# A change to a kernel

A Trainium2 kernel in Tile for eight cores. Each change is traced through the code before it is run; then its result is given, and at the end why.

## The inputs

From the reference program:

~~~python
kernel_name = 'mk_vit_tower_cls_d1_tok_img768_r4_7d6f1a'
~~~

The reference program's inputs, by name, type and shape, before any split over the cores:

~~~text
x: bfloat16 [16, 3, 96, 96]
cls_tok: bfloat16 [1, 1, 192]
L0_tok_ln_gamma: bfloat16 [3840]
L0_tok_ln_beta: bfloat16 [3840]
L0_tok_W: bfloat16 [3840, 192]
L0_tok_b: bfloat16 [192]
L0_attn_w_q: bfloat16 [192, 192]
L0_attn_b_q: bfloat16 [192]
L0_attn_w_k: bfloat16 [192, 192]
L0_attn_b_k: bfloat16 [192]
L0_attn_w_v: bfloat16 [192, 192]
L0_attn_b_v: bfloat16 [192]
L0_attn_w_o: bfloat16 [192, 192]
L0_attn_b_o: bfloat16 [192]
L0_attn_bias_table: bfloat16 [257, 12]
L0_ffn_router_w: bfloat16 [192, 8]
L0_ffn_w_gate: bfloat16 [8, 192, 192]
L0_ffn_w_up: bfloat16 [8, 192, 192]
L0_ffn_w_down: bfloat16 [8, 192, 192]
L0_ffn_ws_gate: bfloat16 [192, 768]
L0_ffn_ws_up: bfloat16 [192, 768]
L0_ffn_ws_down: bfloat16 [768, 192]
L0_ffn_sg_w: bfloat16 [192, 1]
L0_ffn_sg_b: bfloat16 [1]
~~~

## The kernel

This version passes the check below.

~~~python
import numpy as np
import ml_dtypes
from concourse import bass, mybir
from concourse.libnrt import ArmIdentity, get_dma_mask_from_physical
BF = mybir.dt.bfloat16
F16 = mybir.dt.float16
F32 = mybir.dt.float32
AF = mybir.ActivationFunctionType
ALU = mybir.AluOpType
AX = mybir.AxisListType
EPS = 1e-5
NT = 101
SLOT = {(0, -1): 0, (0, 0): 1, (0, 1): 2, (0, 2): 3, (-1, 0): 4, (-1, 1): 5, (1, 0): 6, (1, 1): 7}
def input_shard_spec():
    return {"x": (("core_a", "core_b", "hbm"), None, None, None)}
def _consts():
    c0 = np.zeros((36, 38))
    for b in range(2):
        for c in range(3):
            for i in range(6):
                p = b * 18 + c * 6 + i
                c0[p, c * 12 + b * 6 + i] = 1
                c0[p, 36] = i > 0
                c0[p, 37] = i < 5
    parts = {"ident": np.eye(128)}
    negblk = np.zeros((128, NT))
    j2bd = np.zeros((128, NT))
    j2 = np.zeros((128, 37))
    i2 = np.zeros((128, 37))
    for b in range(2):
        for q in range(37):
            for k in range(37):
                negblk[64 * b + q, 64 * b + k] = -1
            j2bd[64 * b + q, 64 * b + 36 - q] = 1
            j2[64 * b + q, 36 - q] = 1
            i2[64 * b + q, q] = 1
    parts["negblk"], parts["j2bd"], parts["j2"], parts["i2"] = negblk, j2bd, j2, i2
    up = np.zeros((128, 4))
    up[0, 1] = up[1, 2] = 1
    parts["up"] = up
    patch = np.zeros(128)
    for b in range(2):
        patch[64 * b + 1 : 64 * b + 37] = 1
    sele = np.zeros((8, 12, 128))
    for j in range(6):
        for c in range(2):
            for p in range(128):
                sele[(256 * j + 2 * p + c) // 192, 2 * j + c, p] = 1
    offs, cols, o = {}, [], 0
    for k, v in parts.items():
        offs[k] = (o, v.shape[1])
        cols.append(v)
        o += v.shape[1]
    b16 = lambda a: a.astype(ml_dtypes.bfloat16)
    cf = np.stack([np.where(patch > 0, EPS, 1.0), patch, 1 - patch], 1).astype(np.float32)[:NT]
    return b16(c0), b16(np.concatenate(cols, axis=1)), offs, cf, b16(sele.reshape(8, 1536))
def kernel(tc, ins, outs):
    nc = tc.nc
    V, S, G, T, SP = nc.vector, nc.scalar, nc.gpsimd, nc.tensor, nc.sync
    c0_np, cb_np, offs, cf_np, se_np = _consts()
    c0_d = nc.inline_tensor(c0_np)
    cb_d = nc.inline_tensor(cb_np)
    cf_d = nc.inline_tensor(cf_np)
    se_d = nc.inline_tensor(se_np)
    I = ins
    x = I["x"]
    phys = {a.logical: a for a in (ArmIdentity(n, n=128) for n in range(128))}
    with tc.sbuf_pool(name="sb", bufs=1) as sb, tc.psum_pool(name="ps", bufs=1) as ps, tc.manual_schedule():
        def st(shape, dt, name):
            return sb.tile(shape, dt, name=name)
        def pt(shape, bank, name, dt=F32):
            return ps.tile(shape, dt, name=name, tag=f"b{bank}")
        X = st([36, 1540], BF, "X")
        XH = st([36, 2, 96], BF, "XH")
        Xb = st([36, 6, 18, 16], BF, "Xb")
        Xl = st([36, 6, 16, 16], BF, "Xl")
        Xr = st([36, 6, 16, 16], BF, "Xr")
        C0 = st([36, 38], BF, "C0")
        CB = st([128, cb_np.shape[1]], BF, "CB")
        CF = st([NT, 3], F32, "CF")
        I16 = st([128, 128], F16, "I16")
        I32 = st([128, 128], F32, "I32")
        SELE = st([8, 12, 128], BF, "SELE")
        gam = st([128, 30], BF, "gam")
        bet = st([128, 30], BF, "bet")
        gp = st([128, 30], BF, "gp")
        gbt = st([128, 30, 4], BF, "gbt")
        W = st([128, 30, 192], BF, "W")
        Gt = st([128, 30, 128], F16, "Gt")
        raw = st([128, 24, 128], BF, "raw")
        Rb = st([2, 192], BF, "Rb")
        wn = {k: st([96, 2, 192], BF, "wn" + k) for k in "qkvo"}
        wT = {k: st([96, 2, 12, 32], BF, "wT" + k) for k in "qk"}
        wT.update({k: st([96, 2, 192], BF, "wT" + k) for k in "vo"})
        rowp = st([1, 2, 12, 32], BF, "rowp")
        rowd = st([1, 2, 192], BF, "rowd")
        ones = st([1, 128], BF, "ones")
        gap = st([1, 128], BF, "gap")
        den = st([1, 12, 17], BF, "den")
        zz = st([128, 512], BF, "zz")
        pw = st([128, 2], F32, "pw")
        junk = st([1, 1], F32, "junk")
        wg = {k: st([96, 2, 1536], BF, "w" + k) for k in ("g", "u")}
        wsg = {k: st([96, 2, 768], BF, "ws" + k) for k in ("g", "u")}
        wd = st([128, 6, 2, 192], BF, "wd")
        wsd = st([128, 3, 2, 192], BF, "wsd")
        rw = st([96, 2, 8], BF, "rw")
        sgw = st([96, 2], BF, "sgw")
        rw32 = st([96, 2, 9], F32, "rw32")
        sgb = st([1, 9], BF, "sgb")
        tab = st([NT, 37, 12], BF, "tab")
        H = st([128, 18, 128], BF, "H")
        every = st([NT, 8, 192], BF, "every")
        def C(name, p=128):
            o, n = offs[name]
            return CB[0:p, o : o + n]
        xr = x.rearrange("b c (i p) w -> (b c i) (p w)", p=16)
        Wr = I["L0_tok_W"].rearrange("(p k) d -> p k d", k=30)
        row = lambda name: I[name].rearrange("(o d) -> o d", o=1)
        half = lambda name: I[name].rearrange("(c p) d -> p c d", p=96)
        par = lambda name: I[name].rearrange("(p c) d -> p c d", c=2)
        pieces = [(0, 12), (12, 24), (24, 30)]
        V.memset(zz[:], 0.0)
        V.memset(X[:, 0:1], 0.0)
        V.memset(X[:, 1537:1540], 0.0)
        V.memset(XH[:], 0.0)
        V.memset(ones[:], 1.0)
        V.memset(gbt[:], 0.0)
        V.memset(Gt[:].rearrange("p k (b q) -> p (k b) q", b=2)[:, :, 37:64], 0.0)
        V.memset(Gt[:, :, 0::64], 0.0)
        V.memset(raw[:].rearrange("p k (b q) -> p (k b) q", b=2)[:, :, 37:64], 0.0)
        V.memset(raw[:, :, 0::64], 0.0)
        V.memset(raw[:, :, 101:102], 1.0)
        SP.dma_start(out=X[:, 1:1537], in_=xr)
        S.dma_start(out=C0[:], in_=c0_d[:, :])
        SP.dma_start(out=W[:, 0:12], in_=Wr[:, 0:12])
        S.dma_start(out=XH[1:36, 0], in_=xr[0:35, 1440:1536])
        S.dma_start(out=XH[0:35, 1], in_=xr[1:36, 0:96])
        S.dma_start(out=gam[:], in_=I["L0_tok_ln_gamma"].rearrange("(p k) -> p k", k=30))
        S.dma_start(out=bet[:], in_=I["L0_tok_ln_beta"].rearrange("(p k) -> p k", k=30))
        for a, b in pieces[1:]:
            SP.dma_start(out=W[:, a:b], in_=Wr[:, a:b])
        G.dma_start(out=CB[:], in_=cb_d[:, :])
        G.dma_start(out=CF[:], in_=cf_d[:, :])
        G.dma_start(out=Rb[0:1], in_=row("L0_tok_b"))
        G.dma_start(out=Rb[1:2], in_=I["cls_tok"].rearrange("a b d -> (a b) d"))
        G.memset(tab[:], 0.0)
        bt = I["L0_attn_bias_table"][92:129, :]
        for b in range(2):
            G.dma_start(out=tab[64 * b : 64 * b + 37], in_=bass.AP(bt.tensor, bt.offset, [[12, 37], [12, 37], [1, 12]]))
        for k in "qk":
            SP.dma_start(out=wn[k][:], in_=half("L0_attn_w_" + k))
        G.memset(rowp[:], 0.0)
        for n, k in enumerate("qk"):
            G.dma_start(out=rowp[0:1, n, :, 0:16], in_=I["L0_attn_b_" + k].rearrange("(o h d) -> o h d", o=1, d=16))
        for n, k in enumerate("vo"):
            G.dma_start(out=rowd[0:1, n], in_=row("L0_attn_b_" + k))
        for k in "vo":
            SP.dma_start(out=wn[k][:], in_=par("L0_attn_w_" + k))
        SP.dma_start(out=rw[:], in_=par("L0_ffn_router_w"))
        SP.dma_start(out=sgw[:], in_=I["L0_ffn_sg_w"].rearrange("(p c) e -> p (c e)", c=2))
        for k, n in (("g", "gate"), ("u", "up")):
            SP.dma_start(out=wsg[k][:], in_=par("L0_ffn_ws_" + n))
        for k, n in (("g", "gate"), ("u", "up")):
            for c in range(2):
                SP.dma_start(
                    out=wg[k][:, c].rearrange("p (e h) -> p e h", h=192),
                    in_=I["L0_ffn_w_" + n].rearrange("e (p c) h -> c p e h", c=2)[c],
                )
        SP.dma_start(out=SELE[:], in_=se_d.rearrange("p (c m) -> p c m", m=128))
        dn = lambda a: a.rearrange("(j p c) d -> p j (c d)", p=128, c=2)
        SP.dma_start(out=wsd[:].rearrange("p j c d -> p j (c d)"), in_=dn(I["L0_ffn_ws_down"]))
        SP.dma_start(out=wd[:].rearrange("p j c d -> p j (c d)"), in_=dn(I["L0_ffn_w_down"].rearrange("e h d -> (e h) d")))
        S.activation(junk[:], ones[0:1, 0:1], AF.Exp)
        def spin(bank, n, cols=512):
            t = pt([128, 512], bank, f"spin{bank}")
            for _ in range(n):
                T.matmul(t[:, 0:cols], lhsT=zz[:, 0:128], rhs=zz[:, 0:cols], start=True, stop=True)
        spin(6, 6)
        G.memset(pw[:, 0:1], -0.5)
        G.memset(pw[:, 1:2], 0.5)
        G.tensor_copy(I16[:], C("ident"))
        G.memset(sgb[:], 0.0)
        G.dma_start(out=sgb[:, 8:9], in_=row("L0_ffn_sg_b"))
        for k in "qk":
            G.memset(wT[k][:], 0.0)
        LT = st([NT, 4], F16, "LT")
        G.tensor_copy(LT[:, 2:3], CF[:, 2:3])
        win = lambda o: X[:, 1 + o : 1537 + o].rearrange("p (r j q) -> p j r q", r=16, q=16)
        V.tensor_copy(Xb[:, :, 1:17], win(0))
        V.tensor_copy(Xl[:], win(-1))
        V.memset(Xl[:, 0, :, 0:1], 0.0)
        V.tensor_copy(Xr[:], win(1))
        V.memset(Xr[:, 5, :, 15:16], 0.0)
        for n in range(2):
            V.tensor_scalar(Xb[:, :, 17 * n], XH[:, n].rearrange("p (j q) -> p j q", q=16), C0[:, 36 + n : 37 + n], None, op0=ALU.mult)
        for n in range(2):
            for s, d in ((1, 0), (0, 1), (2, 2)):
                V.tensor_copy(gp[:, 9 * n + 3 * d : 9 * n + 3 * d + 3], gam[:, 15 * n + 3 * s : 15 * n + 3 * s + 3])
        for s in (3, 4):
            V.tensor_copy(
                gp[:, 18 + 6 * (s - 3) : 24 + 6 * (s - 3)].rearrange("p (a c) -> p a c", c=3),
                gam[:].rearrange("p (a c) -> p a c", c=15)[:, :, 3 * s : 3 * s + 3],
            )
        V.tensor_copy(gbt[:, :, 0], gam[:])
        V.tensor_copy(gbt[:, :, 1], bet[:])
        Gp = pt([NT, NT + 1], 6, "Gp")
        P = pt([NT, 192], 4, "P")
        Rp = pt([3, 192], 5, "Rp")
        kk = [p2 * 15 + s * 3 + c for p2 in range(2) for s in (1, 0, 2) for c in range(3)]
        kk += [p2 * 15 + s * 3 + c for s in (3, 4) for p2 in range(2) for c in range(3)]
        banks = [(1, 2), (0, 3), (4, 5), (6, 7)]
        off_of = {v: k for k, v in SLOT.items()}
        gram = []
        def windows(n):
            t = pt([128, 2, 3, 72], n, f"T{n}")
            for m, slot in enumerate(banks[n]):
                dy, off = off_of[slot]
                for j in range(6):
                    if off == -1:
                        lw = Xl[:, j].rearrange("p r q -> p (r q)")[:, 0::2]
                    elif off == 2:
                        lw = Xr[:, j].rearrange("p r q -> p (r q)")[:, 1::2]
                    else:
                        lw = Xb[:, j, 1 + dy : 17 + dy].rearrange("p r q -> p (r q)")[:, off::2]
                    T.matmul(t[:, m].rearrange("p c (bi j) -> p (c bi) j", j=6)[:, :, j], lhsT=lw, rhs=C0[:, 0:36], start=True, stop=True)
            a, b = banks[n]
            for m, slot in enumerate(banks[n]):
                S.activation(
                    raw[:, 3 * slot : 3 * slot + 3].rearrange("p c (b q) -> p c b q", b=2)[:, :, :, 1:37],
                    t[:, m].rearrange("p c (b n) -> p c b n", b=2),
                    AF.Copy,
                )
        def stats(slot, first=False, last=False):
            for c in range(3):
                r = raw[:, 3 * slot + c]
                for rep in range(2 if slot in (1, 2) else 1):
                    T.matmul(Gp[:], lhsT=r[:, 0:NT], rhs=r[:, 0 : NT + 1], start=(first and c == 0 and rep == 0), stop=(last and c == 2))
        def gmul(k0, slots):
            n = 3 * slots[1] - 3 * slots[0]
            V.tensor_tensor(
                Gt[:, k0 : k0 + n].rearrange("p k (b q) -> p k b q", b=2)[:, :, :, 1:37],
                raw[:, 3 * slots[0] : 3 * slots[1]].rearrange("p k (b q) -> p k b q", b=2)[:, :, :, 1:37],
                gp[:, k0 : k0 + n].unsqueeze(2).unsqueeze(3).to_broadcast([128, n, 2, 36]),
                op=ALU.mult,
            )
        def embed(a, b):
            for n in range(a, b):
                T.matmul(P[:], lhsT=Gt[:, n, 0:NT], rhs=W[:, kk[n]], start=(n == 0), stop=False)
        def srows(n):
            for k in range(*pieces[n]):
                T.matmul(Rp[:], lhsT=gbt[:, k, 0:3], rhs=W[:, k], start=(k == 0), stop=False)
        windows(0)
        windows(1)
        gmul(0, (0, 3))
        gmul(9, (1, 4))
        stats(1, first=True)
        stats(2)
        windows(2)
        gmul(18, (4, 6))
        windows(3)
        gmul(24, (6, 8))
        stats(0)
        stats(3)
        srows(0)
        embed(0, 9)
        stats(4)
        stats(5)
        stats(6)
        stats(7, last=True)
        mu = st([NT, 1], F32, "mu")
        V.tensor_scalar(mu[:], Gp[:, NT : NT + 1], 1.0 / 3840, None, op0=ALU.mult)
        scr = st([NT, NT], F32, "scr")
        e2 = st([NT, 1], F32, "e2")
        V.tensor_tensor_reduce(scr[:], Gp[:, 0:NT], C("ident", NT)[:, 0:NT], 1.0 / 3840, 0.0, ALU.mult, ALU.add, e2[:])
        msq = st([NT, 1], F32, "msq")
        V.tensor_tensor(msq[:], mu[:], mu[:], op=ALU.mult)
        V.tensor_scalar(LT[:, 0:1], mu[:], -1.0, None, op0=ALU.mult)
        var = st([NT, 1], F32, "var")
        V.tensor_tensor(var[:], e2[:], msq[:], op=ALU.subtract)
        V.tensor_scalar(var[:], var[:], 0.0, CF[:, 0:1], op0=ALU.max, op1=ALU.add)
        sd = st([NT, 1], F32, "sd")
        G.tensor_tensor(sd[:], var[:], pw[0:NT, 1:2], op=ALU.pow)
        rs = st([NT, 2], F32, "rs")
        G.tensor_tensor(rs[:, 0:1], var[:], pw[0:NT, 0:1], op=ALU.pow)
        V.tensor_scalar(rs[:, 1:2], var[:], EPS, None, op0=ALU.mult)
        V.tensor_tensor(LT[:, 1:2], sd[:], CF[:, 1:2], op=ALU.mult)
        srows(1)
        embed(9, 24)
        srows(2)
        T.matmul(Rp[:], lhsT=C("up", 2)[:, 0:3], rhs=Rb[:], start=False, stop=True)
        R = st([3, 192], F16, "R")
        S.copy(R[:], Rp[:])
        embed(24, 30)
        Lp = pt([3, NT], 6, "Lp", F16)
        T.transpose(Lp[:], LT[:, 0:3], I16[0:NT, 0:NT])
        L = st([3, NT], F16, "L")
        V.tensor_copy(L[:], Lp[:])
        T.matmul(P[:], lhsT=L[:], rhs=R[:], start=False, stop=True)
        tb32 = st([NT, 37], F32, "tb32")
        V.tensor_reduce(tb32[:], tab[:], AX.X, ALU.add)
        Bt2 = st([NT, 37], BF, "Bt2")
        V.tensor_scalar(Bt2[:], tb32[:], 1.0 / 12, None, op0=ALU.mult)
        Btbd = st([NT, NT], BF, "Btbd")
        G.memset(Btbd[:], 0.0)
        for b in range(2):
            G.tensor_copy(Btbd[64 * b : 64 * b + 37, 64 * b : 64 * b + 37], Bt2[64 * b : 64 * b + 37])
        G.memset(gap[:], 0.0)
        G.memset(gap[:, 37:64], 1.0)
        G.memset(den[:], 0.0)
        G.memset(den[:, :, 16:17], 1.0)
        V16 = st([NT, 12, 17], F16, "V16")
        G.memset(V16[:, :, 16:17], 1.0)
        def wtrans(k, bank):
            p = pt([96, 2, 2, 96], bank, "wt" + k, BF)
            for ci in range(2):
                for co in range(2):
                    T.transpose(p[:, ci, co], wn[k][:, co, ci::2], C("ident", 96)[:, 0:96])
            if k in "qk":
                S.copy(wT[k][:, :, :, 0:16], p[:].rearrange("p i o (h d) -> p i (o h) d", d=16))
            else:
                S.copy(wT[k][:].rearrange("p i (m o) -> p i m o", o=2), p[:].rearrange("p i o m -> p i m o"))
        wtrans("q", 0)
        wtrans("k", 1)
        wtrans("v", 2)
        wtrans("o", 3)
        def layernorm(src, name, rstd_bias, dt):
            bs = st([NT, 6], F32, name + "bs")
            V.bn_stats(bs[:], src)
            ba = st([NT, 2], F32, name + "ba")
            V.bn_aggr(ba[:], bs[:])
            ve = st([NT, 1], F32, name + "ve")
            V.tensor_scalar(ve[:], ba[:, 1:2], rstd_bias, None, op0=ALU.add)
            r = st([NT, 1], F32, name + "r")
            G.tensor_tensor(r[:], ve[:], pw[0:NT, 0:1], op=ALU.pow)
            xn = st([NT, 192], dt, name + "xn")
            V.tensor_scalar(xn[:], src, ba[:, 0:1], r[:], op0=ALU.subtract, op1=ALU.mult)
            return xn
        def tk(t, c):
            return t[:, c].rearrange("p (b q) -> p b q", b=2)[:, :, 0:37]
        xn = layernorm(P[:], "l1", rs[:, 1:2], F16)
        h0 = st([NT, 192], F32, "h0")
        S.activation(h0[:], P[:], AF.Copy, scale=rs[:, 0:1])
        qp = pt([128, 3, 74], 5, "qp")
        kp = pt([128, 3, 74], 6, "kp")
        for n, p in ((0, qp), (1, kp)):
            for g in range(3):
                T.matmul(p[:, g], lhsT=rowp[0:1, n, 4 * g : 4 * g + 4].rearrange("p h d -> p (h d)"), rhs=ones[0:1, 0:74], start=(g == 0), stop=False)
        Sp = [pt([NT, 3, 37], j, f"Sp{j}") for j in range(4)]
        bc = lambda a, n=3: a.unsqueeze(1).to_broadcast([NT, n, 37])
        for j in range(4):
            T.matmul(Sp[j][:], lhsT=Btbd[:], rhs=bc(C("j2", NT)), start=True, stop=False)
        tp = pt([96, 2, 128], 7, "tp", F16)
        for c in range(2):
            T.transpose(tp[:, c, 0:NT], xn[:, c::2], I16[0:NT, 0:NT])
        hT = st([96, 2, 128], F16, "hT")
        V.tensor_copy(hT[:, :, 0:NT], tp[:, :, 0:NT])
        for k, p in (("q", qp), ("k", kp)):
            for g in range(3):
                for c in range(2):
                    T.matmul(p[:, g], lhsT=wT[k][:, c, 4 * g : 4 * g + 4].rearrange("p h d -> p (h d)"), rhs=tk(hT, c), start=False, stop=(g == 2 and c == 1))
        qT = st([128, 3, 74], F16, "qT")
        kT = st([128, 3, 74], F16, "kT")
        S.activation(qT[:], qp[:], AF.Copy, scale=0.25)
        V.tensor_copy(kT[:], kp[:])
        vp = pt([NT, 192], 7, "vp")
        T.matmul(vp[:], lhsT=ones[0:1, 0:NT], rhs=rowd[0:1, 0], start=True, stop=False)
        for c in range(2):
            T.matmul(vp[:], lhsT=hT[:, c, 0:NT], rhs=wT["v"][:, c], start=False, stop=(c == 1))
        def scores(out, lhs, rhs, g, j, stop):
            for b in range(2):
                T.matmul(
                    out[j][64 * b : 64 * b + 37, g],
                    lhsT=lhs[32 * j : 32 * j + 32, g, 37 * b : 37 * b + 37],
                    rhs=rhs[32 * j : 32 * j + 32, g, 37 * b : 37 * b + 37],
                    start=False,
                    stop=stop,
                )
        for g in range(3):
            for j in range(4):
                scores(Sp, qT, kT, g, j, g == 2)
        S.copy(V16[:, :, 0:16], vp[:].rearrange("p (h d) -> p h d", d=16))
        STp = [pt([NT, 3, 37], 4 + j, f"STp{j}") for j in range(4)]
        for j in range(4):
            T.matmul(STp[j][:], lhsT=C("j2bd", NT), rhs=bc(Bt2[:]), start=True, stop=False)
        for g in range(3):
            for j in range(4):
                scores(STp, kT, qT, g, j, False)
        mx = st([NT, 4, 3], F32, "mx")
        D = st([NT, 4, 3, 37], BF, "D")
        PT = st([NT, 4, 3, 37], F16, "PT")
        dmul = lambda eng, j: eng.tensor_tensor(D[:, j], bc(C("i2", NT)), mx[:, j].unsqueeze(2).to_broadcast([NT, 3, 37]), op=ALU.mult)
        for j in range(4):
            V.tensor_reduce(mx[:, j], Sp[j][:], AX.X, ALU.max)
        for j in (0, 1):
            dmul(G, j)
        for j in (2, 3):
            dmul(V, j)
        for j in (0, 2, 1, 3):
            T.matmul(STp[j][:], lhsT=C("negblk", NT), rhs=D[:, j], start=False, stop=True)
            S.activation(PT[:, j], STp[j][:], AF.Exp)
        S.activation(junk[:], ones[0:1, 0:1], AF.Silu)
        AV = pt([NT, 12, 17], 0, "AV")
        T.matmul(AV[:], lhsT=gap[0:1, 0:NT], rhs=den[:], start=True, stop=False)
        for h in range(12):
            for b in range(2):
                r = slice(64 * b, 64 * b + 37)
                T.matmul(AV[r, h], lhsT=PT[r, h % 4, h // 4], rhs=V16[r, h], start=False, stop=(h == 11))
        rden = st([NT, 12], F32, "rden")
        V.reciprocal(rden[:], AV[:, :, 16])
        ctx = st([NT, 192], F16, "ctx")
        V.tensor_tensor(ctx[:].rearrange("p (h d) -> p h d", d=16), AV[:, :, 0:16], rden[:].unsqueeze(2).to_broadcast([NT, 12, 16]), op=ALU.mult)
        op = pt([NT, 192], 1, "op")
        T.matmul(op[:], lhsT=ones[0:1, 0:NT], rhs=rowd[0:1, 1], start=True, stop=False)
        cp = pt([96, 2, 128], 2, "cp", F16)
        for c in range(2):
            T.transpose(cp[:, c, 0:NT], ctx[:, c::2], I16[0:NT, 0:NT])
        cT = st([96, 2, 128], F16, "cT")
        V.tensor_copy(cT[:, :, 0:NT], cp[:, :, 0:NT])
        for c in range(2):
            T.matmul(op[:], lhsT=cT[:, c, 0:NT], rhs=wT["o"][:, c], start=False, stop=(c == 1))
        h1 = st([NT, 192], F32, "h1")
        V.tensor_tensor(h1[:], h0[:], op[:], op=ALU.add)
        G.tensor_copy(I32[:], C("ident"))
        G.tensor_copy(rw32[:, :, 0:8], rw[:])
        G.tensor_copy(rw32[:, :, 8], sgw[:])
        G.memset(H[:].rearrange("p k (b q) -> p (k b) q", b=2)[:, :, 37:64], 0.0)
        dT = st([8, 128], F16, "dT")
        G.memset(dT[:], 0.0)
        G.memset(every[:], 0.0)
        xn2 = layernorm(h1[:], "l2", EPS, F32)
        tp2 = pt([96, 2, 128], 4, "tp2")
        for c in range(2):
            T.transpose(tp2[:, c, 0:NT], xn2[:, c::2], I32[0:NT, 0:NT])
        h2T = st([96, 2, 128], F16, "h2T")
        V.tensor_copy(h2T[:, :, 0:NT], tp2[:, :, 0:NT])
        h2f = st([96, 2, 128], F32, "h2f")
        S.copy(h2f[:, :, 0:NT], tp2[:, :, 0:NT])
        up = {}
        def proj(grp, bg, bu):
            up[grp] = [pt([128, 6, 74], bg, f"g{grp}"), pt([128, 6, 74], bu, f"u{grp}")]
            for p, k in zip(up[grp], ("g", "u")):
                src = wsg[k] if grp == 0 else wg[k]
                for ch in range(6):
                    o = (0 if grp == 0 else 768 * (grp - 1)) + 256 * (ch // 2) + ch % 2
                    for c in range(2):
                        T.matmul(p[:, ch], lhsT=src[:, c, o : o + 255 : 2], rhs=tk(h2T, c), start=(c == 0), stop=(c == 1))
        sg = [st([128, 6, 74], BF, f"sg{n}") for n in range(3)]
        su = [None] + [st([128, 6, 74], BF, f"su{n}") for n in (1, 2)]
        proj(0, 5, 6)
        rp = pt([NT, 9], 7, "rp")
        T.matmul(rp[:], lhsT=ones[0:1, 0:NT], rhs=sgb[:], start=True, stop=False)
        for c in range(2):
            T.matmul(rp[:], lhsT=h2f[:, c, 0:NT], rhs=rw32[:, c], start=False, stop=(c == 1))
        S.activation(sg[0][:], up[0][0][:], AF.Silu)
        lg = st([NT, 9], F32, "lg")
        V.tensor_copy(lg[:], rp[:])
        v8 = st([NT, 8], F32, "v8")
        V.max(v8[:], lg[:, 0:8])
        nb = st([NT, 1], F32, "nb")
        V.tensor_scalar(nb[:], v8[:, 0:1], v8[:, 1:2], -0.5, op0=ALU.add, op1=ALU.mult)
        mk = st([NT, 8], F32, "mk")
        V.tensor_scalar(mk[:], lg[:, 0:8], v8[:, 1:2], None, op0=ALU.is_ge)
        t8 = st([NT, 8], F32, "t8")
        S.activation(t8[:], lg[:, 0:8], AF.Tanh, bias=nb[:])
        ta = st([NT, 1], F32, "ta")
        S.activation(ta[:], lg[:, 8:9], AF.Tanh, scale=0.5)
        Hv = lambda n: H[:, 6 * n : 6 * n + 6].rearrange("p c (b q) -> p (c b) q", b=2)[:, :, 0:37]
        v3 = lambda t: t[:].rearrange("p c (b q) -> p (c b) q", b=2)
        V.tensor_tensor(Hv(0), v3(sg[0]), v3(up[0][1]), op=ALU.mult)
        al = st([NT, 2], F32, "al")
        V.tensor_scalar(al[:, 1:2], ta[:], -0.25, 0.25, op0=ALU.mult, op1=ALU.add)
        dg1 = st([NT, 8], F32, "dg1")
        V.scalar_tensor_tensor(dg1[:], t8[:], 1.0, mk[:], op0=ALU.add, op1=ALU.mult)
        dg = st([NT, 8], F16, "dg")
        V.tensor_scalar(dg[:], dg1[:], al[:, 1:2], None, op0=ALU.mult)
        V.tensor_scalar(al[:, 0:1], ta[:], 0.5, 0.5, op0=ALU.mult, op1=ALU.add)
        proj(1, 0, 2)
        S.activation(sg[1][:], up[1][0][:], AF.Silu)
        dp = pt([8, NT], 4, "dp", F16)
        T.transpose(dp[:], dg[:], I16[0:NT, 0:NT])
        V.tensor_copy(dT[:, 0:NT], dp[:])
        proj(2, 3, 1)
        S.activation(sg[2][:], up[2][0][:], AF.Silu)
        gb = []
        for grp, bank in ((1, 7), (2, 4)):
            g = pt([128, 6, 74], bank, f"gb{grp}")
            gb.append(g)
            for ch in range(6):
                T.matmul(g[:, ch], lhsT=SELE[:, 6 * (grp - 1) + ch], rhs=dT[:].rearrange("p (b q) -> p b q", b=2)[:, :, 0:37], start=True, stop=True)
        o1 = pt([NT, 192], 5, "o1")
        for ch in range(6):
            T.matmul(o1[:], lhsT=H[:, ch, 0:NT], rhs=wsd[:, ch // 2, ch % 2], start=(ch == 0), stop=(ch == 5))
        o2 = pt([NT, 192], 6, "o2")
        t1 = st([NT, 192], F32, "t1")
        mine = st([NT, 192], BF, "mine")
        V.tensor_tensor(su[1][:], sg[1][:], up[1][1][:], op=ALU.mult)
        V.tensor_tensor(Hv(1), v3(su[1]), v3(gb[0]), op=ALU.mult)
        for ch in range(6):
            T.matmul(o2[:], lhsT=H[:, 6 + ch, 0:NT], rhs=wd[:, ch // 2, ch % 2], start=(ch == 0), stop=False)
        V.tensor_tensor(su[2][:], sg[2][:], up[2][1][:], op=ALU.mult)
        V.tensor_tensor(Hv(2), v3(su[2]), v3(gb[1]), op=ALU.mult)
        V.scalar_tensor_tensor(t1[:], o1[:], al[:, 0:1], h1[:], op0=ALU.mult, op1=ALU.add)
        for ch in range(6, 12):
            T.matmul(o2[:], lhsT=H[:, 6 + ch, 0:NT], rhs=wd[:, ch // 2, ch % 2], start=False, stop=(ch == 11))
        V.tensor_tensor(mine[:], t1[:], o2[:], op=ALU.add)
        ov = outs[0].rearrange("(r b) q d -> b q r d", b=2)
        SP.dma_start(out=ov[0][:, 0], in_=mine[0:37])
        S.dma_start(out=ov[1][:, 0], in_=mine[64:NT])
        with tc.collective(replica_groups=[list(range(8))], shared_outs=[every[:]], sems=2) as cc:
            recv, sent = cc.sems
            for arm in tc.SwitchCoreId([mybir.EngineType.Pool], n=128):
                r = arm.logical % 8
                base = arm.logical - r
                dst = phys[base].pa
                to = lambda k: get_dma_mask_from_physical(phys[base + k].pa.phys, dst.phys)
                if r:
                    cc.remote_dma(every[:, r], mine[:], remote_sem=recv, pid=dst.pnc, routing_id=dst.rid, dma_engine_mask=to(r), local_sem=sent)
                    cc.wait_inc(sent, bin(to(r)).count("1"), acquire=[every[:]], acquire_for_writing=[mine[:]])
                else:
                    cc.wait_entry_barrier(synchronizes=[every[:]])
                    cc.wait_inc(recv, sum(bin(to(k)).count("1") for k in range(1, 8)), acquire=[every[:]])
        SP.dma_start(out=ov[0][:, 1:8], in_=every[0:37, 1:8])
        S.dma_start(out=ov[1][:, 1:8], in_=every[64:NT, 1:8])
~~~

## The check

Each version is built for the chip and then run in the instruction-level simulator with its race detector on. The run must end, and the outputs must be finite and agree with the reference within bounds. A version can fail by a data race, a semaphore race, a deadlock, NaN or inf, wrong values, a read of memory that it has not written, or a refusal by the build. The simulator fills memory that was never written with NaN and refuses most reads of bytes that still belong to an earlier tile. Tile gives a tile its slot at its first write; tiles of one tag take their slots in the order in which the code first writes them, while other ready work may be reordered; a deadlock over slots is found when the kernel is built. The race detector takes semaphore waits and drains, with what follows from them, as order. Queue order serves between TensorE's matmuls and transposes, except in the row-tile case below; on another engine it does not order a compute instruction's write after an earlier compute instruction's read, whatever the distance. It also counts as data races, when nothing orders them, two engines on one PSUM bank and 32-partition quadrant, reads included; two matmuls from different row tiles of one tiling mode into one bank and quadrant; and two Pool instructions in which different Q7 cores both read or both write the same 16 partitions, the cores being counted from each operand's start partition. A wait on an engine's compute instruction covers its earlier compute instructions. Most reads of SBUF or PSUM bytes last written under another tensor's name are refused, padding included.

## Change 1, to the kernel above

~~~diff
--- before.py
+++ after.py
@@ -79,15 +79,14 @@
         CB = st([128, cb_np.shape[1]], BF, "CB")
         CF = st([NT, 3], F32, "CF")
         I16 = st([128, 128], F16, "I16")
-        I32 = st([128, 128], F32, "I32")
         SELE = st([8, 12, 128], BF, "SELE")
         gam = st([128, 30], BF, "gam")
         bet = st([128, 30], BF, "bet")
         gp = st([128, 30], BF, "gp")
         gbt = st([128, 30, 4], BF, "gbt")
         W = st([128, 30, 192], BF, "W")
-        Gt = st([128, 30, 128], F16, "Gt")
-        raw = st([128, 24, 128], BF, "raw")
+        Gt = st([128, 30, 130], F16, "Gt")
+        raw = st([128, 24, 130], BF, "raw")
         Rb = st([2, 192], BF, "Rb")
         wn = {k: st([96, 2, 192], BF, "wn" + k) for k in "qkvo"}
         wT = {k: st([96, 2, 12, 32], BF, "wT" + k) for k in "qk"}
@@ -106,7 +105,7 @@
         wsd = st([128, 3, 2, 192], BF, "wsd")
         rw = st([96, 2, 8], BF, "rw")
         sgw = st([96, 2], BF, "sgw")
-        rw32 = st([96, 2, 9], F32, "rw32")
+        rwc = st([96, 2, 9], BF, "rwc")
         sgb = st([1, 9], BF, "sgb")
         tab = st([NT, 37, 12], BF, "tab")
         H = st([128, 18, 128], BF, "H")
@@ -120,41 +119,39 @@
         half = lambda name: I[name].rearrange("(c p) d -> p c d", p=96)
         par = lambda name: I[name].rearrange("(p c) d -> p c d", c=2)
         pieces = [(0, 12), (12, 24), (24, 30)]
+        S.activation(junk[:], pw[0:1, 0:1], AF.Exp)
+        SP.dma_start(out=X[:, 1:1537], in_=xr)
+        SP.dma_start(out=W[:, 0:12], in_=Wr[:, 0:12])
+        SP.dma_start(out=gam[:], in_=I["L0_tok_ln_gamma"].rearrange("(p k) -> p k", k=30))
+        SP.dma_start(out=bet[:], in_=I["L0_tok_ln_beta"].rearrange("(p k) -> p k", k=30))
+        for a, b in pieces[1:]:
+            SP.dma_start(out=W[:, a:b], in_=Wr[:, a:b])
+        S.dma_start(out=XH[1:36, 0], in_=xr[0:35, 1440:1536])
+        S.dma_start(out=XH[0:35, 1], in_=xr[1:36, 0:96])
+        V.memset(pw[:, 0:1], -0.5)
+        V.memset(pw[:, 1:2], 0.5)
         V.memset(zz[:], 0.0)
+        V.memset(XH[:], 0.0)
         V.memset(X[:, 0:1], 0.0)
         V.memset(X[:, 1537:1540], 0.0)
-        V.memset(XH[:], 0.0)
+        V.memset(tab[:], 0.0)
         V.memset(ones[:], 1.0)
         V.memset(gbt[:], 0.0)
-        V.memset(Gt[:].rearrange("p k (b q) -> p (k b) q", b=2)[:, :, 37:64], 0.0)
-        V.memset(Gt[:, :, 0::64], 0.0)
-        V.memset(raw[:].rearrange("p k (b q) -> p (k b) q", b=2)[:, :, 37:64], 0.0)
-        V.memset(raw[:, :, 0::64], 0.0)
-        V.memset(raw[:, :, 101:102], 1.0)
-        SP.dma_start(out=X[:, 1:1537], in_=xr)
-        S.dma_start(out=C0[:], in_=c0_d[:, :])
-        SP.dma_start(out=W[:, 0:12], in_=Wr[:, 0:12])
-        S.dma_start(out=XH[1:36, 0], in_=xr[0:35, 1440:1536])
-        S.dma_start(out=XH[0:35, 1], in_=xr[1:36, 0:96])
-        S.dma_start(out=gam[:], in_=I["L0_tok_ln_gamma"].rearrange("(p k) -> p k", k=30))
-        S.dma_start(out=bet[:], in_=I["L0_tok_ln_beta"].rearrange("(p k) -> p k", k=30))
-        for a, b in pieces[1:]:
-            SP.dma_start(out=W[:, a:b], in_=Wr[:, a:b])
+        V.memset(raw[:, :, 38:66], 0.0)
+        V.memset(raw[:, :, 1:2], 0.0)
+        V.memset(raw[:, :, 102:103], 1.0)
+        V.memset(Gt[:, :, 38:66], 0.0)
+        V.memset(Gt[:, :, 1:2], 0.0)
+        G.dma_start(out=C0[:], in_=c0_d[:, :])
         G.dma_start(out=CB[:], in_=cb_d[:, :])
         G.dma_start(out=CF[:], in_=cf_d[:, :])
-        G.dma_start(out=Rb[0:1], in_=row("L0_tok_b"))
-        G.dma_start(out=Rb[1:2], in_=I["cls_tok"].rearrange("a b d -> (a b) d"))
-        G.memset(tab[:], 0.0)
         bt = I["L0_attn_bias_table"][92:129, :]
         for b in range(2):
             G.dma_start(out=tab[64 * b : 64 * b + 37], in_=bass.AP(bt.tensor, bt.offset, [[12, 37], [12, 37], [1, 12]]))
+        G.dma_start(out=Rb[0:1], in_=row("L0_tok_b"))
+        G.dma_start(out=Rb[1:2], in_=I["cls_tok"].rearrange("a b d -> (a b) d"))
         for k in "qk":
             SP.dma_start(out=wn[k][:], in_=half("L0_attn_w_" + k))
-        G.memset(rowp[:], 0.0)
-        for n, k in enumerate("qk"):
-            G.dma_start(out=rowp[0:1, n, :, 0:16], in_=I["L0_attn_b_" + k].rearrange("(o h d) -> o h d", o=1, d=16))
-        for n, k in enumerate("vo"):
-            G.dma_start(out=rowd[0:1, n], in_=row("L0_attn_b_" + k))
         for k in "vo":
             SP.dma_start(out=wn[k][:], in_=par("L0_attn_w_" + k))
         SP.dma_start(out=rw[:], in_=par("L0_ffn_router_w"))
@@ -171,21 +168,36 @@
         dn = lambda a: a.rearrange("(j p c) d -> p j (c d)", p=128, c=2)
         SP.dma_start(out=wsd[:].rearrange("p j c d -> p j (c d)"), in_=dn(I["L0_ffn_ws_down"]))
         SP.dma_start(out=wd[:].rearrange("p j c d -> p j (c d)"), in_=dn(I["L0_ffn_w_down"].rearrange("e h d -> (e h) d")))
-        S.activation(junk[:], ones[0:1, 0:1], AF.Exp)
+        spun = []
         def spin(bank, n, cols=512):
-            t = pt([128, 512], bank, f"spin{bank}")
+            t = pt([128, 512], bank, f"spin{len(spun)}")
+            spun.append(t)
             for _ in range(n):
                 T.matmul(t[:, 0:cols], lhsT=zz[:, 0:128], rhs=zz[:, 0:cols], start=True, stop=True)
-        spin(6, 6)
-        G.memset(pw[:, 0:1], -0.5)
-        G.memset(pw[:, 1:2], 0.5)
+        spin(6, 7)
+        LT = st([NT, 4], F16, "LT")
         G.tensor_copy(I16[:], C("ident"))
-        G.memset(sgb[:], 0.0)
-        G.dma_start(out=sgb[:, 8:9], in_=row("L0_ffn_sg_b"))
+        G.tensor_copy(LT[:, 2:3], CF[:, 2:3])
+        G.tensor_copy(gbt[:, :, 0], gam[:])
+        G.tensor_copy(gbt[:, :, 1], bet[:])
+        tb6 = st([NT, 37, 6], F32, "tb6")
+        G.tensor_tensor(tb6[:], tab[:, :, 0:6], tab[:, :, 6:12], op=ALU.add)
+        tb3 = st([NT, 37, 3], F32, "tb3")
+        G.tensor_tensor(tb3[:], tb6[:, :, 0:3], tb6[:, :, 3:6], op=ALU.add)
+        tb1 = st([NT, 37], F32, "tb1")
+        G.tensor_tensor(tb1[:], tb3[:, :, 0], tb3[:, :, 1], op=ALU.add)
+        G.tensor_tensor(tb1[:], tb1[:], tb3[:, :, 2], op=ALU.add)
+        Bt2 = st([NT, 37], BF, "Bt2")
+        G.tensor_scalar(Bt2[:], tb1[:], 1.0 / 12, None, op0=ALU.mult)
+        Btbd = st([NT, NT], BF, "Btbd")
+        G.memset(Btbd[:], 0.0)
+        for b in range(2):
+            G.tensor_copy(Btbd[64 * b : 64 * b + 37, 64 * b : 64 * b + 37], Bt2[64 * b : 64 * b + 37])
         for k in "qk":
             G.memset(wT[k][:], 0.0)
-        LT = st([NT, 4], F16, "LT")
-        G.tensor_copy(LT[:, 2:3], CF[:, 2:3])
+        G.memset(rowp[:], 0.0)
+        for n, k in enumerate("qk"):
+            G.dma_start(out=rowp[0:1, n, :, 0:16], in_=I["L0_attn_b_" + k].rearrange("(o h d) -> o h d", o=1, d=16))
         win = lambda o: X[:, 1 + o : 1537 + o].rearrange("p (r j q) -> p j r q", r=16, q=16)
         V.tensor_copy(Xb[:, :, 1:17], win(0))
         V.tensor_copy(Xl[:], win(-1))
@@ -194,16 +206,10 @@
         V.memset(Xr[:, 5, :, 15:16], 0.0)
         for n in range(2):
             V.tensor_scalar(Xb[:, :, 17 * n], XH[:, n].rearrange("p (j q) -> p j q", q=16), C0[:, 36 + n : 37 + n], None, op0=ALU.mult)
-        for n in range(2):
-            for s, d in ((1, 0), (0, 1), (2, 2)):
-                V.tensor_copy(gp[:, 9 * n + 3 * d : 9 * n + 3 * d + 3], gam[:, 15 * n + 3 * s : 15 * n + 3 * s + 3])
-        for s in (3, 4):
-            V.tensor_copy(
-                gp[:, 18 + 6 * (s - 3) : 24 + 6 * (s - 3)].rearrange("p (a c) -> p a c", c=3),
-                gam[:].rearrange("p (a c) -> p a c", c=15)[:, :, 3 * s : 3 * s + 3],
-            )
-        V.tensor_copy(gbt[:, :, 0], gam[:])
-        V.tensor_copy(gbt[:, :, 1], bet[:])
+        g3 = gam[:].rearrange("p (a s c) -> p a s c", a=2, c=3)
+        for s, d in ((1, 0), (0, 1), (2, 2)):
+            V.tensor_copy(gp[:, 0:18].rearrange("p (a s c) -> p a s c", a=2, c=3)[:, :, d], g3[:, :, s])
+        V.tensor_copy(gp[:, 18:30].rearrange("p (s a c) -> p s a c", a=2, c=3), g3[:, :, 3:5].rearrange("p a s c -> p s a c"))
         Gp = pt([NT, NT + 1], 6, "Gp")
         P = pt([NT, 192], 4, "P")
         Rp = pt([3, 192], 5, "Rp")
@@ -227,7 +233,7 @@
             a, b = banks[n]
             for m, slot in enumerate(banks[n]):
                 S.activation(
-                    raw[:, 3 * slot : 3 * slot + 3].rearrange("p c (b q) -> p c b q", b=2)[:, :, :, 1:37],
+                    raw[:, 3 * slot : 3 * slot + 3, 2:130].rearrange("p c (b q) -> p c b q", b=2)[:, :, :, 0:36],
                     t[:, m].rearrange("p c (b n) -> p c b n", b=2),
                     AF.Copy,
                 )
@@ -235,39 +241,41 @@
             for c in range(3):
                 r = raw[:, 3 * slot + c]
                 for rep in range(2 if slot in (1, 2) else 1):
-                    T.matmul(Gp[:], lhsT=r[:, 0:NT], rhs=r[:, 0 : NT + 1], start=(first and c == 0 and rep == 0), stop=(last and c == 2))
+                    T.matmul(Gp[:], lhsT=r[:, 1 : NT + 1], rhs=r[:, 1 : NT + 2], start=(first and c == 0 and rep == 0), stop=(last and c == 2))
         def gmul(k0, slots):
             n = 3 * slots[1] - 3 * slots[0]
             V.tensor_tensor(
-                Gt[:, k0 : k0 + n].rearrange("p k (b q) -> p k b q", b=2)[:, :, :, 1:37],
-                raw[:, 3 * slots[0] : 3 * slots[1]].rearrange("p k (b q) -> p k b q", b=2)[:, :, :, 1:37],
+                Gt[:, k0 : k0 + n, 2:130].rearrange("p k (b q) -> p k b q", b=2)[:, :, :, 0:36],
+                raw[:, 3 * slots[0] : 3 * slots[1], 2:130].rearrange("p k (b q) -> p k b q", b=2)[:, :, :, 0:36],
                 gp[:, k0 : k0 + n].unsqueeze(2).unsqueeze(3).to_broadcast([128, n, 2, 36]),
                 op=ALU.mult,
             )
         def embed(a, b):
             for n in range(a, b):
-                T.matmul(P[:], lhsT=Gt[:, n, 0:NT], rhs=W[:, kk[n]], start=(n == 0), stop=False)
+                T.matmul(P[:], lhsT=Gt[:, n, 1 : NT + 1], rhs=W[:, kk[n]], start=(n == 0), stop=False)
         def srows(n):
             for k in range(*pieces[n]):
                 T.matmul(Rp[:], lhsT=gbt[:, k, 0:3], rhs=W[:, k], start=(k == 0), stop=False)
         windows(0)
+        spin(7, 1)
         windows(1)
+        spin(7, 1)
         gmul(0, (0, 3))
         gmul(9, (1, 4))
+        srows(0)
+        windows(2)
+        gmul(18, (4, 6))
         stats(1, first=True)
         stats(2)
-        windows(2)
-        gmul(18, (4, 6))
         windows(3)
         gmul(24, (6, 8))
         stats(0)
         stats(3)
-        srows(0)
-        embed(0, 9)
         stats(4)
         stats(5)
         stats(6)
         stats(7, last=True)
+        embed(0, 9)
         mu = st([NT, 1], F32, "mu")
         V.tensor_scalar(mu[:], Gp[:, NT : NT + 1], 1.0 / 3840, None, op0=ALU.mult)
         scr = st([NT, NT], F32, "scr")
@@ -279,6 +287,16 @@
         var = st([NT, 1], F32, "var")
         V.tensor_tensor(var[:], e2[:], msq[:], op=ALU.subtract)
         V.tensor_scalar(var[:], var[:], 0.0, CF[:, 0:1], op0=ALU.max, op1=ALU.add)
+        for n, k in enumerate("vo"):
+            G.dma_start(out=rowd[0:1, n], in_=row("L0_attn_b_" + k))
+        G.memset(sgb[:], 0.0)
+        G.dma_start(out=sgb[:, 8:9], in_=row("L0_ffn_sg_b"))
+        G.memset(gap[:], 0.0)
+        G.memset(gap[:, 37:64], 1.0)
+        G.memset(den[:], 0.0)
+        G.memset(den[:, :, 16:17], 1.0)
+        V16 = st([NT, 12, 17], F16, "V16")
+        G.memset(V16[:, :, 16:17], 1.0)
         sd = st([NT, 1], F32, "sd")
         G.tensor_tensor(sd[:], var[:], pw[0:NT, 1:2], op=ALU.pow)
         rs = st([NT, 2], F32, "rs")
@@ -297,20 +315,6 @@
         L = st([3, NT], F16, "L")
         V.tensor_copy(L[:], Lp[:])
         T.matmul(P[:], lhsT=L[:], rhs=R[:], start=False, stop=True)
-        tb32 = st([NT, 37], F32, "tb32")
-        V.tensor_reduce(tb32[:], tab[:], AX.X, ALU.add)
-        Bt2 = st([NT, 37], BF, "Bt2")
-        V.tensor_scalar(Bt2[:], tb32[:], 1.0 / 12, None, op0=ALU.mult)
-        Btbd = st([NT, NT], BF, "Btbd")
-        G.memset(Btbd[:], 0.0)
-        for b in range(2):
-            G.tensor_copy(Btbd[64 * b : 64 * b + 37, 64 * b : 64 * b + 37], Bt2[64 * b : 64 * b + 37])
-        G.memset(gap[:], 0.0)
-        G.memset(gap[:, 37:64], 1.0)
-        G.memset(den[:], 0.0)
-        G.memset(den[:, :, 16:17], 1.0)
-        V16 = st([NT, 12, 17], F16, "V16")
-        G.memset(V16[:, :, 16:17], 1.0)
         def wtrans(k, bank):
             p = pt([96, 2, 2, 96], bank, "wt" + k, BF)
             for ci in range(2):
@@ -320,10 +324,12 @@
                 S.copy(wT[k][:, :, :, 0:16], p[:].rearrange("p i o (h d) -> p i (o h) d", d=16))
             else:
                 S.copy(wT[k][:].rearrange("p i (m o) -> p i m o", o=2), p[:].rearrange("p i o m -> p i m o"))
+        spin(5, 3)
         wtrans("q", 0)
         wtrans("k", 1)
         wtrans("v", 2)
         wtrans("o", 3)
+        lnst = {}
         def layernorm(src, name, rstd_bias, dt):
             bs = st([NT, 6], F32, name + "bs")
             V.bn_stats(bs[:], src)
@@ -335,6 +341,7 @@
             G.tensor_tensor(r[:], ve[:], pw[0:NT, 0:1], op=ALU.pow)
             xn = st([NT, 192], dt, name + "xn")
             V.tensor_scalar(xn[:], src, ba[:, 0:1], r[:], op0=ALU.subtract, op1=ALU.mult)
+            lnst[name] = (ba, r)
             return xn
         def tk(t, c):
             return t[:, c].rearrange("p (b q) -> p b q", b=2)[:, :, 0:37]
@@ -350,6 +357,7 @@
         bc = lambda a, n=3: a.unsqueeze(1).to_broadcast([NT, n, 37])
         for j in range(4):
             T.matmul(Sp[j][:], lhsT=Btbd[:], rhs=bc(C("j2", NT)), start=True, stop=False)
+        spin(7, 3)
         tp = pt([96, 2, 128], 7, "tp", F16)
         for c in range(2):
             T.transpose(tp[:, c, 0:NT], xn[:, c::2], I16[0:NT, 0:NT])
@@ -421,21 +429,22 @@
             T.matmul(op[:], lhsT=cT[:, c, 0:NT], rhs=wT["o"][:, c], start=False, stop=(c == 1))
         h1 = st([NT, 192], F32, "h1")
         V.tensor_tensor(h1[:], h0[:], op[:], op=ALU.add)
-        G.tensor_copy(I32[:], C("ident"))
-        G.tensor_copy(rw32[:, :, 0:8], rw[:])
-        G.tensor_copy(rw32[:, :, 8], sgw[:])
+        G.tensor_copy(rwc[:, :, 0:8], rw[:])
+        G.tensor_copy(rwc[:, :, 8], sgw[:])
         G.memset(H[:].rearrange("p k (b q) -> p (k b) q", b=2)[:, :, 37:64], 0.0)
         dT = st([8, 128], F16, "dT")
         G.memset(dT[:], 0.0)
-        G.memset(every[:], 0.0)
-        xn2 = layernorm(h1[:], "l2", EPS, F32)
-        tp2 = pt([96, 2, 128], 4, "tp2")
-        for c in range(2):
-            T.transpose(tp2[:, c, 0:NT], xn2[:, c::2], I32[0:NT, 0:NT])
+        spin(4, 6)
+        xn2 = layernorm(h1[:], "l2", EPS, F16)
+        xf = st([NT, 192], F32, "xf")
+        V.tensor_scalar(xf[:], h1[:], lnst["l2"][0][:, 0:1], lnst["l2"][1][:], op0=ALU.subtract, op1=ALU.mult)
+        tp2 = pt([96, 2, 128], 4, "tp2", F16)
+        for c in range(2):
+            T.transpose(tp2[:, c, 0:NT], xn2[:, c::2], I16[0:NT, 0:NT])
         h2T = st([96, 2, 128], F16, "h2T")
         V.tensor_copy(h2T[:, :, 0:NT], tp2[:, :, 0:NT])
-        h2f = st([96, 2, 128], F32, "h2f")
-        S.copy(h2f[:, :, 0:NT], tp2[:, :, 0:NT])
+        xl = st([NT, 192], F16, "xl")
+        V.tensor_tensor(xl[:], xf[:], xn2[:], op=ALU.subtract)
         up = {}
         def proj(grp, bg, bu):
             up[grp] = [pt([128, 6, 74], bg, f"g{grp}"), pt([128, 6, 74], bu, f"u{grp}")]
@@ -448,10 +457,16 @@
         sg = [st([128, 6, 74], BF, f"sg{n}") for n in range(3)]
         su = [None] + [st([128, 6, 74], BF, f"su{n}") for n in (1, 2)]
         proj(0, 5, 6)
+        tp3 = pt([96, 2, 128], 4, "tp3", F16)
+        for c in range(2):
+            T.transpose(tp3[:, c, 0:NT], xl[:, c::2], I16[0:NT, 0:NT])
+        h2l = st([96, 2, 128], F16, "h2l")
+        V.tensor_copy(h2l[:, :, 0:NT], tp3[:, :, 0:NT])
         rp = pt([NT, 9], 7, "rp")
         T.matmul(rp[:], lhsT=ones[0:1, 0:NT], rhs=sgb[:], start=True, stop=False)
-        for c in range(2):
-            T.matmul(rp[:], lhsT=h2f[:, c, 0:NT], rhs=rw32[:, c], start=False, stop=(c == 1))
+        for t in (h2T, h2l):
+            for c in range(2):
+                T.matmul(rp[:], lhsT=t[:, c, 0:NT], rhs=rwc[:, c], start=False, stop=(t is h2l and c == 1))
         S.activation(sg[0][:], up[0][0][:], AF.Silu)
         lg = st([NT, 9], F32, "lg")
         V.tensor_copy(lg[:], rp[:])
@@ -494,6 +509,7 @@
         o2 = pt([NT, 192], 6, "o2")
         t1 = st([NT, 192], F32, "t1")
         mine = st([NT, 192], BF, "mine")
+        G.memset(every[:], 0.0)
         V.tensor_tensor(su[1][:], sg[1][:], up[1][1][:], op=ALU.mult)
         V.tensor_tensor(Hv(1), v3(su[1]), v3(gb[0]), op=ALU.mult)
         for ch in range(6):
~~~

### Trace

1. The diff hunk by hunk.
- `I32` goes; `Gt` and `raw` widen from 128 to 130 columns.
- `rw32` (F32) becomes `rwc` (BF).
- Opening block: the Exp warm-up moves to the front and now reads `pw`. Input DMAs go ahead of the V memsets. The `pw` memsets move to V and `tab`'s to V. The `XH` DMAs on S now stand above `V.memset(XH[:], 0.0)`. The memsets of `raw` and `Gt` use columns 1, 38:66 and 102.
- Spin tiles get numbered names. `tb6`, `tb3`, `tb1`, `Bt2` and `Btbd` are built on Pool early; `gbt` copies move to Pool; the `rowp` DMAs move.
- `gp` copies are merged through `g3`.
- `windows`, `stats`, `gmul` and `embed` shift their columns; spins on bank 7; stats, `srows(0)` and `embed` are reordered.
- `rowd`, `sgb`, `gap`, `den` and `V16` setup moves below `var`.
- `spin(5, 3)`, `spin(7, 3)`, `spin(4, 6)`; `lnst`.
- Router path: F16 `xn2`, F32 `xf`, residual `xl`, `tp3` in bank 4, `h2l`, four accumulating matmuls.
- `every` is zeroed later.

2. Column shift. With view `2:130` split as b=2, q=64, slice `0:36` gives columns 2..37 and 66..101. Zeros cover column 1 and columns 38..65, 65 being the second image's class column. The ones column is 102. `r[:, 1 : NT + 1]` is 1..101 and the rhs reaches 102, so `Gp` keeps column 101 as the sum. `Gt[:, n, 1 : NT + 1]` reads 1..101, all written. Old column k is new column k+1 throughout, and nothing unwritten is read.

3. First instruction of the body. It is `S.activation(junk[:], pw[0:1, 0:1], AF.Exp)`. Who has written `pw[0:1, 0:1]` by then? `pw = st([128, 2], F32, "pw")` only makes the tile. The writers are `V.memset(pw[:, 0:1], -0.5)` and `V.memset(pw[:, 1:2], 0.5)`, and both stand several lines later. The pool has bufs=1 and every tile its own name, so no earlier tile supplies the bytes under that name either.

4. Could the scheduler place the memset first? Dependencies are tracked from accesses in traced order: the activation is a read, the memset a later write of the same bytes, so the edge makes the memset wait for the activation (write after read). A legal order therefore never puts the memset ahead. In the earlier version the operand was `ones[0:1, 0:1]`, with `V.memset(ones[:], 1.0)` printed above the activation, so that read was covered. Here it is not. The read meets never-written bytes on every schedule; it is the first compute instruction on ScalarE. That `junk` is read nowhere does not remove the read.

5. `XH`. Now `S.dma_start(out=XH[1:36, 0], ...)` and `S.dma_start(out=XH[0:35, 1], ...)` precede `V.memset(XH[:], 0.0)`. The memset covers 36 × 2 × 96, including both DMA targets. By traced order it is a write after those writes, so it waits for them and then zeroes the halo. `Xb[:, :, 17 * n]` for n = 0, 1 takes `XH` times the mask, so the vertical neighbours across row boundaries become zero where pixels should be. This is a second fault: finite but wrong values in shifted patches with dy = ±1 on their edge rows.

6. Other moved initialisations. The X DMA fills 1:1537 while the memsets touch 0 and 1537:1540: disjoint. `tab` memset precedes the two bias DMAs in text. `rowp` memset precedes its DMAs. `gbt` memset on V precedes the Pool copies of `gam` and `bet`. `sgb` memset precedes its one-element DMA. `gap`, `den`, `V16` and `rowd` are all written before the attention code reads them. These close.

7. Pool bias table. `tb6` adds halves 0:6 and 6:12, `tb3` adds 0:3 and 3:6, and `tb1` sums three columns in two steps: twelve terms, then 1/12. All operands are SBUF, which the Trainium skill's PSUM page requires of Pool. The copies into `Btbd` run 0..36 to 0..36 and 64..100 to 64..100, so partitions stay with their own cores. Partitions 37..63 of `tab` are zeros. Sound.

8. `gp`. For d=0, s=1, a=1 the target is 9 and the source 15+3 = 18, as before. For s=3, a=1 the target is 18+3 = 21, source 15+9 = 24: same mapping as the old loop.

9. Banks. The first spin takes bank 6 before `Gp`. The two bank 7 spins precede `T3`, which is in bank 3, so there is no clash. `spin(5, 3)` follows `S.copy(R[:], Rp[:])`, the last use of `Rp`, and precedes `qp`. `spin(7, 3)` precedes `tp`. `spin(4, 6)` follows the Exp read of `STp0` and precedes `tp2`. Then `tp2`, `tp3`, `dp` and `gb2` run in text order, each read by V before the next is written. Every writer and reader belongs to a tile with a release, so the cycles have an order.

10. Router. `xl` = `xf` − `xn2` in F16; `h2T` plus `h2l` recovers nearly the F32 value, and the weights were bf16 at source, so `rwc` loses nothing. `tp3` reads only columns 0:NT after the transposes write them. One start and one stop in `rp`. It holds.

11. Weighing. The read of `pw` before any write is certain, and comes at the start of execution. The zeroed halo is equally certain but shows only when the outputs are compared, so it ranks second. The complaint expected is the unwritten read itself. The forecast is a failure at the warm-up activation.

Verdict before the run: it reads memory that it has not written, or goes out of bounds (chance of passing: 3 in 100).

### Result

The version read memory that it had not written, or went out of bounds.

~~~text
concourse.bass_interp.WorkerFailure: Worker process crashed during simulation: 1 (exit code 1), 2 (exit code 1), 3 (exit code 1), 4 (exit code 1), 5 (exit code 1), 6 (exit code 1), 7 (exit code 1), 8 (exit code 1)
Worker 1 raised RuntimeError: Attempt to read data for sbuf tensor pw_138 (id: 38) accessed memory that's uninitialized
(The other workers' errors are in this exception's `raised`, and on stderr.)
~~~

## Trying a fix

Steps 3 and 4 found it: `pw_138` in worker 1's message is the tile `pw`, read by the opening Exp before either `pw` memset. Step 5's `XH` memset, which now follows its two DMAs, is the same ordering slip and is mended too.

~~~diff
--- before.py
+++ after.py
@@ -120,5 +120,4 @@
         par = lambda name: I[name].rearrange("(p c) d -> p c d", c=2)
         pieces = [(0, 12), (12, 24), (24, 30)]
-        S.activation(junk[:], pw[0:1, 0:1], AF.Exp)
         SP.dma_start(out=X[:, 1:1537], in_=xr)
         SP.dma_start(out=W[:, 0:12], in_=Wr[:, 0:12])
@@ -127,10 +126,11 @@
         for a, b in pieces[1:]:
             SP.dma_start(out=W[:, a:b], in_=Wr[:, a:b])
+        V.memset(pw[:, 0:1], -0.5)
+        V.memset(pw[:, 1:2], 0.5)
+        S.activation(junk[:], pw[0:1, 0:1], AF.Exp)
+        V.memset(zz[:], 0.0)
+        V.memset(XH[:], 0.0)
         S.dma_start(out=XH[1:36, 0], in_=xr[0:35, 1440:1536])
         S.dma_start(out=XH[0:35, 1], in_=xr[1:36, 0:96])
-        V.memset(pw[:, 0:1], -0.5)
-        V.memset(pw[:, 1:2], 0.5)
-        V.memset(zz[:], 0.0)
-        V.memset(XH[:], 0.0)
         V.memset(X[:, 0:1], 0.0)
         V.memset(X[:, 1537:1540], 0.0)
~~~

The Exp now follows the write of its operand, and the halo DMAs overwrite a zeroed `XH`, so the shifted patches get their pixels on their edge rows. The patch adds no tile and no instruction. The remaining risk is a fault behind the early stop, in the Pool bias table, the reused spin banks or the two-part router sum. The other moved initialisations and the shifted columns stay covered, so a pass is more likely than not. Chance of passing: 77 in 100.

The patched version passed the check.

The pass confirms that the two reorderings together clear the unwritten read and give outputs within bounds; neither reordering was run alone, and the patched version was not run on a chip. The patch cures the fault: the Exp's operand now has a producer. It gives up the Exp's place as first instruction and lets the two `XH` DMAs wait for the `XH` memset; the rest of the change stays.

## Why change 1 failed

Tile orders accesses as the code traces them, so a read needs its write above it; a write traced below waits for the read. The check's statement gives the other half: memory never written holds NaN, and a version can fail by reading it. Before the change the warm-up read `ones[0:1, 0:1]`, below `V.memset(ones[:], 1.0)`.

The rule for the second fault is that of two writes to the same bytes the later traced one stays. The memset of `XH` used to stand above both halo DMAs.

On a chip this read alone does no harm to the outputs: its result goes to `junk`, whose value no instruction reads. The failing version would still be wrong there by the code, since `V.memset(XH[:], 0.0)` is traced after the two `XH` DMAs and zeroes the halo (not run). The patched version has that memset above the DMAs.

The trace in hindsight. Steps 3 and 4 decided it: no writer of `pw` before the activation, and a traced write-after-read edge that bars the scheduler from swapping them.

Step 7 gives one false reason, "so partitions stay with their own cores". Pool's cores are counted from each operand's start partition, so the copy that starts at partition 64 puts core 0 on partitions 64 to 79, while `G.memset(Btbd[:], 0.0)`, which starts at 0, has core 4 there. No fault came of it: the patched version leaves these lines as they are and passes.

The second fault, the halo in step 5, is not in the patched version, whose `XH` memset precedes both DMAs; its effect was not run.

To carry over. When a warm-up or other early instruction is moved to the front of a Tile kernel or given a new operand, find the write of that operand above it in traced order, and when DMAs are hoisted, check that no memset of the bytes they write is left below them; a memset of other bytes of the tile, like those of `X` here, may stay below.
